# A change to a kernel

A Trainium2 kernel in raw Bass for eight cores. Each change is traced through the code before it is run; then its result is given, and at the end why.

## The inputs

From the reference program:

~~~python
kernel_name = 'mk_sandwich_d1_jaxref_1024_d296aa'
def setup_inputs(seed: int = 0):
    np.random.seed(seed)
    _w = jnp.asarray
    def _L0_attn_setup():
        import jax, jax.numpy as jnp
        import numpy as np
        D = 1024
        H = 16
        S = 2048
        B = 2
        LN_EPS = 1e-05
        key = jax.random.key(seed)
        ks = jax.random.split(key, 8)
        x = jax.random.normal(ks[0], (B, S, D), dtype=jnp.float32)
        W_w = jax.random.normal(ks[1], (3 * D, D), dtype=jnp.float32) * 0.02
        W_b = jnp.zeros((3 * D,), dtype=jnp.float32)
        proj_w = jax.random.normal(ks[2], (D, D), dtype=jnp.float32) * 0.02
        proj_b = jnp.zeros((D,), dtype=jnp.float32)
        ln_g = jnp.ones((D,), dtype=jnp.float32)
        ln_b = jnp.zeros((D,), dtype=jnp.float32)
        rpb = jax.random.normal(ks[3], (2 * S - 1, H), dtype=jnp.float32)
        return {'x': x, 'W_w': W_w, 'W_b': W_b, 'proj_w': proj_w, 'proj_b': proj_b, 'ln_g': ln_g, 'ln_b': ln_b, 'rpb': rpb}
    _L0_attn_in = _L0_attn_setup()
    def _L0_ffn_setup():
        import jax, jax.numpy as jnp
        import numpy as np
        HIDDEN = 1024
        INNER = 4096
        def _weight_quant(w):
            scale = 1.0 / jnp.clip(jnp.mean(jnp.abs(w)), 1e-05)
            wq = jnp.clip(jnp.round(w * scale), -1.0, 1.0) / scale
            return w + jax.lax.stop_gradient(wq - w)
        def _act_quant(x):
            scale = 127.0 / jnp.clip(jnp.max(jnp.abs(x), axis=-1, keepdims=True), 1e-05)
            xq = jnp.clip(jnp.round(x * scale), -128.0, 127.0) / scale
            return x + jax.lax.stop_gradient(xq - x)
        def _bitlinear(x, w):
            return jnp.einsum('bsi,oi->bso', _act_quant(x), _weight_quant(w))
        key = jax.random.key(seed)
        k0, k1, k2, k3 = jax.random.split(key, 4)
        x = jax.random.normal(k0, (4, 2048, HIDDEN), dtype=jnp.float32)
        w_gate = jax.random.normal(k1, (INNER, HIDDEN), dtype=jnp.float32) / np.sqrt(HIDDEN)
        w_up = jax.random.normal(k2, (INNER, HIDDEN), dtype=jnp.float32) / np.sqrt(HIDDEN)
        w_down = jax.random.normal(k3, (HIDDEN, INNER), dtype=jnp.float32) / np.sqrt(INNER)
        return {'x': x, 'w_gate': w_gate, 'w_up': w_up, 'w_down': w_down}
    _L0_ffn_in = _L0_ffn_setup()
    _d = {
        "L0_attn_x": _L0_attn_in["x"],
        "L0_attn_W_w": _L0_attn_in["W_w"],
        "L0_attn_W_b": _L0_attn_in["W_b"],
        "L0_attn_proj_w": _L0_attn_in["proj_w"],
        "L0_attn_proj_b": _L0_attn_in["proj_b"],
        "L0_attn_ln_g": _L0_attn_in["ln_g"],
        "L0_attn_ln_b": _L0_attn_in["ln_b"],
        "L0_attn_rpb": _L0_attn_in["rpb"],
        "L0_ffn_w_gate": _L0_ffn_in["w_gate"],
        "L0_ffn_w_up": _L0_ffn_in["w_up"],
        "L0_ffn_w_down": _L0_ffn_in["w_down"],
    }
    _x0 = _d["L0_attn_x"]
    _d["L0_attn_x"] = jax.random.normal(jax.random.fold_in(jax.random.key(seed), 1), (8, 2048, 1024), dtype=_x0.dtype)
    del _x0
    return _d
~~~

## The kernel

This version passes the check below. Parts that the changes do not touch are left out, as marked.

~~~python
import numpy as np
from contextlib import ExitStack
import concourse.bass as bass
import concourse.mybir as mybir
from concourse.ap import AP
from concourse.bass_utils import run_bass_kernel_spmd
from concourse.alu_op_type import AluOpType
F32 = mybir.dt.float32
BF16 = mybir.dt.bfloat16
F8 = mybir.dt.float8e4
I32 = mybir.dt.int32
AF = mybir.ActivationFunctionType
AX = mybir.AxisListType
OP = AluOpType
D = 1024
H = 16
INNER = 4096
S = 2048
NT = S // 128
NP = H // 2
R = 2 * S - 1
NEG = -1.0e30
GROUPS = [(hp, qd, kt) for hp in range(NP) for qd in range(4) for kt in range(4 * qd + 4)]
NG = len(GROUPS)
PER_PAIR = NG // NP
LAG = 2
def first_of_quarter(gg):
    return GROUPS[gg][2] == 0
def last_of_quarter(gg):
    return GROUPS[gg][2] == 4 * GROUPS[gg][1] + 3
def quarter_of(gg):
    return GROUPS[gg][0] * 4 + GROUPS[gg][1]
def end_of_quarter(q):
    return PER_PAIR * (q // 4) + (4, 12, 24, 40)[q % 4]
def columns(gg):
    _, qd, kt = GROUPS[gg]
    j = max(0, kt - 4 * qd)
# ... lines 38 to 44 stand in the diff
def units_by(gg):
    return U_EARLY + (NU - U_EARLY) * _COLS[gg + 1] // _COLS[NG]
def group_of_unit(u):
    return min(gg for gg in range(NG) if units_by(gg) > u)
def small_uses():
    order, at = [], {}
    for f in range(4):
        order += [("q", 0, f), ("k", 0, f)]
    ready = {m: group_of_unit(32 * (UNITS.index(("sum", m)) + 1) - 1) + 4 for m in range(3)}
    for gg in range(NG):
        if last_of_quarter(gg):
            hp, qd, _ = GROUPS[gg]
            at[gg] = len(order)
# ... lines 58 to 64 stand in the diff
    return order, at
SMALL, SMALL_AT = small_uses()
def small_index(kind, a, b):
    return SMALL.index((kind, a, b))
class Own:
    def __init__(self, sem):
        self.sem = sem
        self.n = 0
    def inc(self, ins):
        self.n += 1
        ins.then_inc(self.sem, 1)
    def wait(self, E):
        E.wait_ge(self.sem, self.n)
def build():
    nc = bass.Bass("TRN2", target_bir_lowering=False)
# ... lines 80 to 86 stand in the diff
    projb_row = din("projb_row", [1, D])
    lng_row = din("lng_row", [1, D])
    lnb_row = din("lnb_row", [1, D])
    rpbmt = din("rpbmt", [H * R])
    wgT = din("wgT", [D, INNER])
# ... lines 92 to 98 stand in the diff
    wu_dram = nc.dram_tensor("wu_q", [D, INNER], F8, kind="Internal").ap()
    wd_dram = nc.dram_tensor("wd_q", [INNER, D], F8, kind="Internal").ap()
    st = ExitStack()
    with st:
        def sem(nm):
            return st.enter_context(nc.semaphore(nm))
# ... lines 105 to 118 stand in the diff
                                                 sem("v_mv2"), sem("p_rs2"))
        v_x1, v_mv3, p_rs3, v_sx, a_xi, v_xq = (sem("v_x1"), sem("v_mv3"), sem("p_rs3"), sem("v_sx"),
                                                sem("a_xi"), sem("v_xq"))
        t_tr, a_tr = sem("t_tr"), sem("a_tr")
        t_gu, a_silu, v_prod, v_sg, a_gi, v_gq = (sem("t_gu"), sem("a_silu"), sem("v_prod"), sem("v_sg"),
                                                  sem("a_gi"), sem("v_gq"))
        v_mvo, p_rso, a_o, p_fin, s_out = sem("v_mvo"), sem("p_rso"), sem("a_o"), sem("p_fin"), sem("s_out")
        place, offset = {}, {}
        def region(start, parts):
            for nm, shape, dt, size in parts:
                n = size * int(np.prod(shape[1:]))
                start = (start + 31) // 32 * 32
                place[nm] = nc.alloc_sbuf_tensor_at(nm, shape, dt, offset=start)
                offset[nm] = start
# ... lines 133 to 139 stand in the diff
            ("wsum", [128, 3], F32, 4), ("mw", [128, 3], F32, 4), ("th", [128, 3], F32, 4), ("nth", [128, 3], F32, 4),
            ("mv1", [128, 2], F32, 4), ("rs1", [128, 1], F32, 4), ("mv2", [128, 2], F32, 4), ("rs2", [128, 1], F32, 4),
# ... lines 142 to 145 left out
        e1 = region(e0, [("oT", [128, NP, S], BF16, 2), ("wproj_bf", [128, 8, D], BF16, 2)])
        e2 = region(e1, [("wg_sb", [128, 8, INNER], F8, 1)])
# ... lines 148 to 157 stand in the diff
                         ("x1b", [128, 3, D], F32, 4), ("xq_tm", [128, D], BF16, 2), ("xq_fm", [128, 2, 8, 128], BF16, 2),
                         ("gu", [128, INNER], F32, 4), ("g_act", [128, 2, 512], BF16, 2), ("gq_tm", [128, 2, D], BF16, 2),
                         ("gq_fm", [128, 32, 128], BF16, 2), ("ob", [128, D], F32, 4),
# ... lines 161 to 164 left out
        (id_bf, j_bf, ones_bf, ones_f, wb_sb, wbq_sb, neghalf, mask_sb) = (place[n] for n in (
            "id_bf", "j_bf", "ones_bf", "ones_f", "wb_sb", "wbq_sb", "neghalf", "mask_sb"))
        (mvx, rsx, nbx, st6, wacc, wsum, mw, th, nth) = (place[n] for n in (
            "mvx", "rsx", "nbx", "st6", "wacc", "wsum", "mw", "th", "nth"))
        (mv1, rs1, mv2, rs2, mv3, rs3, c2, sx, rsg, rsu) = (place[n] for n in (
            "mv1", "rs1", "mv2", "rs2", "mv3", "rs3", "c2", "sx", "rsg", "rsu"))
        (mx, mg, sg, rsd, mvo, rso, bo, to) = (place[n] for n in ("mx", "mg", "sg", "rsd", "mvo", "rso", "bo", "to"))
        (oT, wproj_bf, wg_sb, x_sb, wv_bf, xn_fm, wu_sb, v_sb, k_sb, w2) = (place[n] for n in (
            "oT", "wproj_bf", "wg_sb", "x_sb", "wv_bf", "xn_fm", "wu_sb", "v_sb", "k_sb", "w2"))
        (p_sb, wqk_bf, osb, rec, chunk, c1, stage, xn_bf, bv_bc) = (place[n] for n in (
            "p_sb", "wqk_bf", "osb", "rec", "chunk", "c1", "stage", "xn_bf", "bv_bc"))
# ... lines 176 to 180 left out
        with ExitStack() as m:
            ps_v = [psum(m, f"ps_v{i}", [128, D]) for i in range(2)]
            ps_tr = [psum(m, f"ps_tr{i}", [128, D], BF16) for i in range(2)]
            ps_sm = [psum(m, f"ps_sm{i}", [128, 512]) for i in range(2)]
        with ExitStack() as m:
            ps_s = [psum(m, f"ps_s{i}", [128, 2, 512]) for i in range(2)]
            ps_o = psum(m, "ps_o", [128, 512])
            ps_den = psum(m, "ps_den", [128, 512])
        with ExitStack() as m:
            ps_g = [psum(m, f"ps_g{i}", [128, 512]) for i in range(2)]
            ps_u = [psum(m, f"ps_u{i}", [128, 512]) for i in range(2)]
            ps_dn = psum(m, "ps_dn", [128, D])
            ps_pj = psum(m, "ps_pj", [128, 512])
# ... lines 194 to 199 stand in the diff
            return u - 128
        def row_block(mat, i):
            if mat == 2:
# ... lines 203 to 208 left out
        def sync_program(E):
            for t in range(4):
                E.dma_start(out=x_sb[:, t, :], in_=x_in[t * 128:(t + 1) * 128, :]).then_inc(l_x[t], 16)
            E.dma_start(out=wb_sb[:], in_=wb_pc).then_inc(l_const, 16)
            E.dma_start(out=mask_sb[:], in_=mask_in).then_inc(l_const, 16)
            E.dma_start(out=bv_bc[:], in_=AP(wbv_row.tensor, 0, [[0, 128], [1, D]])).then_inc(l_bv, 16)
# ... lines 215 to 258 stand in the diff
            E.dma_start(out=b_bc[:], in_=AP(lnb_row.tensor, 0, [[0, 128], [1, D]])).then_inc(l_bc, 16)
            def load_down(pi):
# ... lines 261 to 284 left out
            store_out(NT - 1)
            E.wait_ge(s_out, 16 * NT)
# ... lines 287 to 308 stand in the diff
                own.inc(E.tensor_scalar(rsx[:, t:t + 1], mvx[:, t, 1:2], 1e-5, None, OP.add))
                own.wait(E)
                own.inc(E.tensor_tensor(rsx[:, t:t + 1], rsx[:, t:t + 1], neghalf[:], OP.pow))
                own.wait(E)
# ... lines 313 to 330 stand in the diff
                own.wait(E)
                E.tensor_tensor(rs[:], rs[:], neghalf[:], OP.pow).then_inc(done, 1)
            def rstd_out(t):
                E.wait_ge(v_mvo, t + 1)
                own.inc(E.tensor_tensor(to[:], mvo[:, 1:2], rsd[:, t:t + 1], OP.mult))
                own.wait(E)
                own.inc(E.tensor_tensor(to[:], to[:], rsd[:, t:t + 1], OP.mult))
                own.wait(E)
                own.inc(E.tensor_scalar(to[:], to[:], 1e-5, None, OP.add))
                own.wait(E)
                own.inc(E.tensor_tensor(to[:], to[:], neghalf[:], OP.pow))
                own.wait(E)
                own.inc(E.tensor_tensor(rso[:], to[:], rsd[:, t:t + 1], OP.mult))
                own.wait(E)
                own.inc(E.tensor_tensor(to[:], mvo[:, 0:1], rso[:], OP.mult))
                own.wait(E)
                E.tensor_tensor(bo[:], c2[:, t:t + 1], to[:], OP.subtract).then_inc(p_rso, 1)
            def add_residual(t):
                E.wait_ge(a_o, t + 1)
                E.tensor_tensor(ob[:], ob[:], x1b[:, t % 3, :], OP.add).then_inc(p_fin, 1)
            def add_bias(t):
                if t < NT:
                    E.wait_ge(a_xpb, t + 1)
                    E.tensor_tensor(yb[:], yb[:], pb_bc[:], OP.add).then_inc(p_xpb, 1)
            E.wait_ge(l_bc, 48)
            add_bias(0)
            for t in range(-1, NT + 2):
# ... lines 358 to 360 left out
                if t + 1 < NT:
                    rstd(t + 1, mv1, rs1, v_mv1, p_rs1)
                    rstd(t + 1, mv2, rs2, v_mv2, p_rs2)
# ... lines 364 to 370 stand in the diff
                if t >= 2:
                    E.wait_ge(a_xtr, t - 1)
                for c in range(8):
                    mm = E.transpose(ps_tr[t % 2][:, c * 128:(c + 1) * 128], xn_bf[:, t % 2, c * 128:(c + 1) * 128], id_bf[:])
                mm.then_inc(t_xtr, 1)
            def values(t):
                if t == 0:
                    E.wait_ge(l_wv, 16 * 8)
# ... lines 379 to 381 left out
                for kc in range(8):
                    for fh in range(2):
                        mm = E.matmul(ps_v[t % 2][:, fh * 512:(fh + 1) * 512], xn_fm[:, kc, t * 128:(t + 1) * 128],
                                      wv_bf[:, kc, fh * 512:(fh + 1) * 512], start=(kc == 0), stop=(kc == 7))
                mm.then_inc(t_v, 1)
# ... lines 387 to 402 stand in the diff
                transpose_x(t)
                if t >= 4 and t % 4 == 0:
# ... lines 405 to 412 left out
            def scores(gg):
                hp, qd, kt = GROUPS[gg]
                n, j = columns(gg)
                q0 = qd * 512 + j
                b0 = q0 - kt * 128
                if gg < 2:
                    E.wait_ge(v_v, NT)
# ... lines 420 to 434 stand in the diff
                quarter = quarter_of(gg)
                E.wait_ge(a_exp, gg + 1)
                if kt == 0:
                    if quarter == 0:
# ... lines 439 to 453 stand in the diff
                if gg >= LAG:
                    weigh_values(gg - LAG)
                    if last_of_quarter(gg - LAG):
                        for n in SMALL_AT[gg - LAG]:
                            small(n)
            def project(t, fh):
# ... lines 460 to 462 left out
                for hp in range(NP):
                    mm = E.matmul(ps_pj[:], oT[:, hp, t * 128:(t + 1) * 128], wproj_bf[:, hp, fh * 512:(fh + 1) * 512],
                                  start=(hp == 0), stop=(hp == NP - 1))
                mm.then_inc(t_pj, 1)
            def transpose_xq(t):
                E.wait_ge(v_xq, t + 1)
                E.wait_ge(a_tr, place_xq(t))
                for c in range(8):
                    mm = E.transpose(ps_t3[:, c * 128:(c + 1) * 128], xq_tm[:, c * 128:(c + 1) * 128], id_bf[:])
                mm.then_inc(t_tr, 1)
            def transpose_gu(t, j):
                E.wait_ge(v_gq, 4 * t + j + 1)
                E.wait_ge(a_tr, place_gu(t, j))
                for c in range(8):
                    mm = E.transpose(ps_t3[:, c * 128:(c + 1) * 128], gq_tm[:, j % 2, c * 128:(c + 1) * 128], id_bf[:])
                mm.then_inc(t_tr, 1)
            def gate_up(t, k):
# ... lines 480 to 488 left out
                for kc in range(8):
                    mm = E.matmul(ps_u[k % 2][:], xq_fm[:, t % 2, kc, :], wu_sb[:, kc, k * 512:(k + 1) * 512],
                                  start=(kc == 0), stop=(kc == 7))
                mm.then_inc(t_gu, 1)
            def down(t, i):
# ... lines 494 to 498 left out
                for kc in range(4 * i, 4 * i + 4):
                    for fh in range(2):
                        mm = E.matmul(ps_dn[:, fh * 512:(fh + 1) * 512], gq_fm[:, kc, :],
                                      wd_sb[:, pi % 4, kc - 4 * i, fh * 512:(fh + 1) * 512],
# ... lines 503 to 510 stand in the diff
            E.wait_ge(l_wu, 32)
# ... lines 512 to 518 stand in the diff
                        gate_up(t, k)
# ... lines 520 to 528 left out
        def vector_program(E):
            own = Own(v_own)
            E.memset(ones_f[:], 1.0)
            E.memset(ones_bf[:], 1.0).then_inc(v_set, 1)
            def stats_x(t):
# ... lines 534 to 536 left out
                own.wait(E)
                E.bn_aggr(mvx[:, t, :], st6[:, t % 2, :]).then_inc(v_mvx, 1)
            def norm_x(t):
# ... lines 540 to 542 left out
                E.tensor_scalar(xn_bf[:, t % 2, :], x_sb[:, t % 4, :], mvx[:, t, 0:1], rsx[:, t:t + 1],
                                OP.subtract, OP.mult).then_inc(v_xn, 1)
            def keep_values(t):
                E.wait_ge(t_v, t + 1)
# ... lines 547 to 596 stand in the diff
                    stats_x(t + 1)
# ... lines 598 to 644 stand in the diff
                if fh == 0:
                    E.wait_ge(p_xpb, t + 1)
                E.tensor_tensor(yb[:, cols], ps_pj[:], yb[:, cols], OP.add).then_inc(v_y, 1)
            def row_stats(of, mv, done):
                E.bn_stats(st6[:, 0, 0:6], of[:, 0:512])
                own.inc(E.bn_stats(st6[:, 0, 6:12], of[:, 512:1024]))
                own.wait(E)
# ... lines 652 to 655 left out
            def norm_y(t):
                E.wait_ge(p_rs1, t + 1)
                own.inc(E.scalar_tensor_tensor(yb[:], yb[:], mv1[:, 0:1], g_bc[:], OP.subtract, OP.mult))
                own.wait(E)
                own.inc(E.scalar_tensor_tensor(yb[:], yb[:], rs1[:], b_bc[:], OP.mult, OP.add))
                own.wait(E)
                row_stats(yb, mv2, v_mv2)
            def residual(t):
# ... lines 664 to 668 left out
                E.scalar_tensor_tensor(x1b[:, t % 3, :], yb[:], rs2[:], xr[:], OP.mult, OP.add).then_inc(v_x1, 1)
                E.wait_ge(v_x1, t + 1)
                row_stats(x1b[:, t % 3, :], mv3, v_mv3)
            def scale_x1(t):
# ... lines 673 to 675 left out
                own.wait(E)
                own.inc(E.reduce_max(s1, yb[:], axis=AX.X, apply_absolute_value=True))
                own.wait(E)
                own.inc(E.tensor_scalar(s1, s1, 1e-5, None, OP.max))
                own.wait(E)
                E.scalar_tensor_tensor(rsg[:, t:t + 1], s1, 1.0 / 127.0, mw[:, 0:1], OP.mult, OP.mult)
                own.inc(E.scalar_tensor_tensor(rsu[:, t:t + 1], s1, 1.0 / 127.0, mw[:, 1:2], OP.mult, OP.mult))
                own.wait(E)
                own.inc(E.reciprocal(s1, s1))
                own.wait(E)
                E.tensor_scalar(s1, s1, 127.0, None, OP.mult).then_inc(v_sx, 1)
# ... lines 687 to 691 left out
            def product(t, k):
# ... lines 693 to 695 left out
                E.tensor_tensor(gu[:, k * 512:(k + 1) * 512], g_act[:, k % 2, :], ps_u[k % 2][:], OP.mult).then_inc(v_prod, 1)
# ... lines 697 to 701 left out
            def scale_gu(t):
                own.wait(E)
                own.inc(E.reduce_max(mg[:, 0:1], mx[:, t % 2, :], axis=AX.X))
                own.wait(E)
                own.inc(E.tensor_scalar(mg[:, 1:2], mg[:, 0:1], rsu[:, t:t + 1], 1e-5, OP.mult, OP.max))
                own.wait(E)
                E.scalar_tensor_tensor(rsd[:, t:t + 1], mg[:, 1:2], 1.0 / 127.0, mw[:, 2:3], OP.mult, OP.mult)
                own.inc(E.reciprocal(mg[:, 0:1], mg[:, 1:2]))
                own.wait(E)
                E.scalar_tensor_tensor(sg[:, t:t + 1], mg[:, 0:1], 127.0, rsu[:, t:t + 1], OP.mult, OP.mult).then_inc(v_sg, 1)
# ... lines 712 to 731 left out
            for t in range(NT + 2):
# ... lines 733 to 769 left out
                if t < NT:
# ... lines 771 to 773 left out
                    round_gu(t, 0)
# ... lines 775 to 802 stand in the diff
                E.wait_ge(l_xr, 16 * (t + 1))
                if t:
                    E.wait_ge(v_xq, t)
                E.activation(yb[:], xr[:], AF.Identity, bias=nbx[:, t:t + 1], scale=rsx[:, t:t + 1]).then_inc(a_xpb, 1)
            def integers_x(t):
                E.wait_ge(v_sx, t + 1)
                E.activation(yb_i[:], yb[:], AF.Identity, scale=sx[:, t:t + 1]).then_inc(a_xi, 1)
# ... lines 810 to 821 left out
            def silu(t, k):
# ... lines 823 to 826 left out
                E.activation(g_act[:, k % 2, :], ps_g[k % 2][:], AF.Silu, scale=rsg[:, t:t + 1]).then_inc(a_silu, 1)
            def integers_gu(t, j):
                if j == 0:
                    E.wait_ge(v_sg, t + 1)
                cols = slice(j * 1024, (j + 1) * 1024)
                E.activation(gu_i[:, cols], gu[:, cols], AF.Identity, scale=sg[:, t:t + 1]).then_inc(a_gi, 1)
            def scale_out(t):
# ... lines 834 to 836 left out
                E.activation(ob[:], ps_dn[:], AF.Identity, bias=bo[:], scale=rso[:]).then_inc(a_o, 1)
# ... lines 838 to 862 left out
        with nc.Block() as block:
            @block.tensor
            def _(E):
                tensor_program(E)
            @block.vector
            def _(E):
                vector_program(E)
            @block.scalar
            def _(E):
                scalar_program(E)
            @block.gpsimd
            def _(E):
                gpsimd_program(E)
            @block.sync
            def _(E):
# ... lines 878 to 880 left out
def _host_inputs(L0_attn_W_w, L0_attn_W_b, L0_attn_proj_w, L0_attn_proj_b,
                 L0_attn_ln_g, L0_attn_ln_b, L0_attn_rpb,
                 L0_ffn_w_gate, L0_ffn_w_up, L0_ffn_w_down):
    f = np.asarray
    Ww = f(L0_attn_W_w, dtype=np.float32)
# ... lines 886 to 892 stand in the diff
        "projb_row": np.ascontiguousarray(f(L0_attn_proj_b, dtype=np.float32).reshape(1, 1024)),
        "lng_row": np.ascontiguousarray(f(L0_attn_ln_g, dtype=np.float32).reshape(1, 1024)),
        "lnb_row": np.ascontiguousarray(f(L0_attn_ln_b, dtype=np.float32).reshape(1, 1024)),
        "rpbmt": np.ascontiguousarray(rpb[::-1, :].T).reshape(-1),
        "wgT": np.ascontiguousarray(f(L0_ffn_w_gate, dtype=np.float32).T),
# ... lines 898 to 906 stand in the diff
           L0_attn_ln_g, L0_attn_ln_b, L0_attn_rpb, L0_ffn_w_gate, L0_ffn_w_up,
           L0_ffn_w_down):
    x = np.asarray(L0_attn_x, dtype=np.float32)
# ... lines 910 to 923 left out
~~~

## The check

Each version is built for the chip and then run in the instruction-level simulator with its race detector on. The run must end, and the outputs must be finite and agree with the reference within bounds. A version can fail by a data race, a semaphore race, a deadlock, NaN or inf, wrong values, a read of memory that it has not written, or a refusal by the build. The simulator fills memory that was never written with NaN and refuses most reads of bytes that still belong to an earlier tile.

## Change 1, to the kernel above

~~~diff
--- before.py
+++ after.py
@@ -38,7 +38,7 @@
     return 512 - 128 * j, 128 * j
 UNITS = [("sum", 0), ("sum", 1), ("sum", 2), ("quant", 0), ("quant", 1), ("quant", 2)]
 NU = 32 * len(UNITS)
-U_EARLY = 8
+U_EARLY = 10
 _COLS = [0]
 for _g in range(NG):
     _COLS.append(_COLS[-1] + columns(_g)[0])
@@ -58,7 +58,7 @@
             if hp + 1 < NP:
                 order += [("q", hp + 1, qd), ("k", hp + 1, qd)]
             for m in range(3):
-                if m in ready and gg >= ready[m]:
+                if m in ready and gg >= ready[m] + 8:
                     order.append(("mean", m, 0))
                     del ready[m]
             at[gg] = range(at[gg], len(order))
@@ -80,7 +80,8 @@
     def din(name, shape):
         return nc.dram_tensor(name, shape, F32, kind="ExternalInput").ap()
     x_in = din("x", [S, D])
-    wqkvT = din("wqkvT", [D, 3 * D])
+    wqk = din("wqk", [NP, 128, 2 * D])
+    wvT = din("wvT", [D, D])
     wb_pc = din("wb_pc", [128, 24])
     wbv_row = din("wbv_row", [1, D])
     wprojT = din("wprojT", [D, D])
@@ -92,7 +93,7 @@
     wuT = din("wuT", [D, INNER])
     wdT = din("wdT", [INNER, D])
     id_in = din("id_in", [128, 128])
-    j_in = din("j_in", [128, 128])
+    j_in = din("j_in", [128, 64])
     mask_in = din("mask_in", [128, 128])
     out = nc.dram_tensor("out", [S, D], F32, kind="ExternalOutput").ap()
     rpb_dram = nc.dram_tensor("rpb_bf", [H * R], BF16, kind="Internal").ap()
@@ -105,14 +106,15 @@
         def sems(nm, n):
             return [sem(nm + str(i)) for i in range(n)]
         v_own, a_own, p_own = sem("v_own"), sem("a_own"), sem("p_own")
-        l_const, l_constp, v_set, l_bv, l_rpb = sem("l_const"), sem("l_constp"), sem("v_set"), sem("l_bv"), sem("l_rpb")
+        l_const, l_id, l_j, v_set, l_bv, l_rpb = (sem("l_const"), sem("l_id"), sem("l_j"), sem("v_set"), sem("l_bv"),
+                                                  sem("l_rpb"))
         l_x, v_mvx, p_rsx, v_xn = sems("l_x", 4), sem("v_mvx"), sem("p_rsx"), sem("v_xn")
         t_xtr, a_xtr, l_wv, t_v, v_v = sem("t_xtr"), sem("a_xtr"), sem("l_wv"), sem("t_v"), sem("v_v")
-        l_wqk, t_sm, v_sm = sem("l_wqk"), sem("t_sm"), sem("v_sm")
-        l_w2, v_w2 = sems("l_w2", 2), sem("v_w2")
-        t_s, a_exp, t_pv, a_ln, a_rec, v_osb, v_o = (sem("t_s"), sem("a_exp"), sem("t_pv"), sem("a_ln"),
-                                                     sem("a_rec"), sem("v_osb"), sem("v_o"))
-        l_ch, v_wu, v_wsum, s_st = sems("l_ch", 3), sem("v_wu"), sem("v_wsum"), sems("s_st", 4)
+        l_wqk, t_sm, a_sm, v_mean = sems("l_wqk", 2), sem("t_sm"), sem("a_sm"), sem("v_mean")
+        l_w2, p_w2 = sems("l_w2", 2), sem("p_w2")
+        t_s, a_exp, t_pv, a_ln, a_rec, a_osb, p_o = (sem("t_s"), sem("a_exp"), sem("t_pv"), sem("a_ln"),
+                                                     sem("a_rec"), sem("a_osb"), sem("p_o"))
+        l_ch, v_wu, v_wsum, v_c1, s_st = sems("l_ch", 4), sem("v_wu"), sem("v_wsum"), sem("v_c1"), sems("s_st", 2)
         l_wp, l_wu, l_wd, t_wd = sem("l_wp"), sem("l_wu"), sems("l_wd", 4), sem("t_wd")
         l_bc, l_xr, a_xpb, p_xpb = sem("l_bc"), sem("l_xr"), sem("a_xpb"), sem("p_xpb")
         t_pj, v_y, v_mv1, p_rs1, v_mv2, p_rs2 = (sem("t_pj"), sem("v_y"), sem("v_mv1"), sem("p_rs1"),
@@ -133,7 +135,7 @@
                 start += n
             return start
         e0 = region(16512, [
-            ("id_bf", [128, 128], BF16, 2), ("j_bf", [128, 128], BF16, 2), ("ones_bf", [128, 64], BF16, 2),
+            ("id_bf", [128, 128], BF16, 2), ("j_bf", [128, 64], BF16, 2), ("ones_bf", [128, 64], BF16, 2),
             ("ones_f", [128, 128], F32, 4), ("wb_sb", [128, 24], F32, 4), ("wbq_sb", [128, 8], F32, 4),
             ("neghalf", [128, 1], F32, 4), ("mvx", [128, NT, 2], F32, 4), ("rsx", [128, NT], F32, 4),
             ("nbx", [128, NT], F32, 4), ("st6", [128, 2, 12], F32, 4), ("wacc", [128, 3, 32], F32, 4),
@@ -148,10 +150,10 @@
         region(e1, [("x_sb", [128, 4, D], F32, 4), ("wv_bf", [128, 8, D], BF16, 2)])
         e3 = region(e2, [("xn_fm", [128, 8, S], BF16, 2)])
         region(e2, [("wu_sb", [128, 8, INNER], F8, 1)])
-        e4 = region(e3, [("v_sb", [128, NT, D], BF16, 2), ("k_sb", [128, 2, S], BF16, 2), ("w2", [128, 2, 2, S], BF16, 2)])
-        e5 = region(e4, [("p_sb", [128, 4, 2, 512], BF16, 2), ("wqk_bf", [128, 2, 8, 128], BF16, 2),
-                         ("osb", [128, 512], F32, 4), ("rec", [128, 512], F32, 4), ("chunk", [128, 3, D], F32, 4),
-                         ("c1", [128, D], BF16, 2), ("stage", [128, 4, D], F8, 1)])
+        e4 = region(e3, [("v_sb", [128, NT, D], BF16, 2), ("k_sb", [128, 2, S], BF16, 2), ("w2", [128, 2, S + 64], BF16, 2)])
+        e5 = region(e4, [("p_sb", [128, 3, 2, 512], BF16, 2), ("wqk_bf", [128, 2, 2, 8, 128], BF16, 2),
+                         ("osb", [128, 512], F32, 4), ("rec", [128, 512], F32, 4), ("chunk", [128, 4, D], F32, 4),
+                         ("c1", [128, 2, D], BF16, 2), ("stage", [128, 2, D], F8, 1)])
         region(e4, [("xn_bf", [128, 2, D], BF16, 2), ("bv_bc", [128, D], F32, 4)])
         e6 = region(e5, [("mask_sb", [128, 128], F32, 4)])
         e7 = region(e3, [("wd_sb", [128, 4, 4, D], F8, 1), ("xr", [128, D], F32, 4), ("yb", [128, D], F32, 4),
@@ -194,6 +196,11 @@
             ps_t3 = psum(m, "ps_t3", [128, D], BF16)
         NSMALL = len(SMALL)
         LAST_QK = max(n for n in range(NSMALL) if SMALL[n][0] != "mean")
+        def small_taken(E, n):
+            if SMALL[n][0] == "mean":
+                E.wait_ge(v_mean, sum(1 for i in range(n + 1) if SMALL[i][0] == "mean"))
+            else:
+                E.wait_ge(a_sm, sum(1 for i in range(n + 1) if SMALL[i][0] != "mean"))
         def unit(u):
             return UNITS[u // 32] + (u % 32,)
         def staged(u):
@@ -215,44 +222,44 @@
             def load_block(u):
                 _, mat, i = unit(u)
                 at, step = row_block(mat, i)
-                if u >= 3:
-                    E.wait_ge(v_wu, u - 2)
-                E.dma_start(out=chunk[:, u % 3, :], in_=AP((wgT, wuT, wdT)[mat].tensor, at, [[step, 128], [1, 1024]])
-                            ).then_inc(l_ch[u % 3], 16)
+                if u >= 4:
+                    E.wait_ge(v_wu, u - 3)
+                E.dma_start(out=chunk[:, u % 4, :], in_=AP((wgT, wuT, wdT)[mat].tensor, at, [[step, 128], [1, 1024]])
+                            ).then_inc(l_ch[u % 4], 16)
             for t in range(4, NT):
                 E.wait_ge(v_xn, t - 3)
                 E.dma_start(out=x_sb[:, t % 4, :], in_=x_in[t * 128:(t + 1) * 128, :]).then_inc(l_x[t % 4], 16)
-                if 6 <= t <= 8:
-                    load_block(t - 6)
+                if 4 <= t <= 7:
+                    load_block(t - 4)
             def store_block(u):
                 _, mat, i = unit(u)
                 at, step = row_block(mat, i)
                 k = staged(u)
                 E.wait_ge(v_wu, u + 1)
                 E.dma_start(out=AP((None, wu_dram, wd_dram)[mat].tensor, at, [[step, 128], [1, 1024]]),
-                            in_=stage[:, k % 4, :]).then_inc(s_st[k % 4], 16)
+                            in_=stage[:, k % 2, :]).then_inc(s_st[k % 2], 16)
             def load_up():
                 E.wait_ge(t_sm, LAST_QK + 1)
-                for i in range(4):
-                    E.wait_ge(s_st[i], 16 * 8)
+                for i in range(2):
+                    E.wait_ge(s_st[i], 16 * 16)
                 for i in range(2):
                     E.dma_start(out=wu_sb[:, 4 * i:4 * i + 4, :],
                                 in_=AP(wu_dram.tensor, i * 512 * INNER, [[INNER, 128], [128 * INNER, 4], [1, INNER]])
                                 ).then_inc(l_wu, 16)
             up_at = max(160, min(u for u in range(NU) if u >= U_EARLY and group_of_unit(u) >= PER_PAIR * (NP - 1) + LAG))
             for u in range(NU):
-                if u >= 3:
+                if u >= 4:
                     load_block(u)
-                if u - 3 >= 128:
-                    store_block(u - 3)
+                if u - 4 >= 128:
+                    store_block(u - 4)
                 if u == up_at:
                     load_up()
-            for u in range(NU - 3, NU):
+            for u in range(NU - 4, NU):
                 store_block(u)
             E.wait_ge(t_pv, NG)
-            E.wait_ge(v_o, 4 * NP)
-            for i in range(4):
-                E.wait_ge(s_st[i], 16 * 16)
+            E.wait_ge(p_o, 4 * NP)
+            for i in range(2):
+                E.wait_ge(s_st[i], 16 * 32)
             E.dma_start(out=xr[:], in_=x_in[0:128, :]).then_inc(l_xr, 16)
             E.dma_start(out=pb_bc[:], in_=AP(projb_row.tensor, 0, [[0, 128], [1, D]])).then_inc(l_bc, 16)
             E.dma_start(out=g_bc[:], in_=AP(lng_row.tensor, 0, [[0, 128], [1, D]])).then_inc(l_bc, 16)
@@ -287,22 +294,25 @@
         def gpsimd_program(E):
             own = Own(p_own)
             def load_qk(hp):
-                for s in range(2):
-                    E.dma_start(out=wqk_bf[:, s, :, :],
-                                in_=AP(wqkvT.tensor, s * D + hp * 128, [[3 * D, 128], [128 * 3 * D, 8], [1, 128]])
-                                ).then_inc(l_wqk, 16)
+                E.dma_start(out=wqk_bf[:, hp % 2, :, :, :].rearrange("p a b c -> p (a b c)"), in_=wqk[hp, :, :]
+                            ).then_inc(l_wqk[hp % 2], 16)
             def load_bias(hp):
                 for s in range(2):
-                    E.dma_start(out=w2[:, hp % 2, s, :],
-                                in_=AP(rpb_dram.tensor, (2 * hp + s) * R + S - 128, [[1, 128], [1, S]])
+                    E.dma_start(out=w2[64 * s:64 * s + 64, hp % 2, :],
+                                in_=AP(rpb_dram.tensor, (2 * hp + s) * R + S - 128, [[1, 64], [1, S + 64]])
                                 ).then_inc(l_w2[hp % 2], 16)
-            E.dma_start(out=id_bf[:], in_=id_in).then_inc(l_constp, 16)
+            def mask_bias(hp):
+                E.wait_ge(l_w2[hp % 2], 32 * (hp // 2 + 1))
+                if hp == 0:
+                    E.wait_ge(l_const, 32)
+                E.tensor_tensor(w2[:, hp % 2, 0:128], w2[:, hp % 2, 0:128], mask_sb[:], OP.add).then_inc(p_w2, 1)
+            E.dma_start(out=id_bf[:], in_=id_in).then_inc(l_id, 16)
             load_qk(0)
             for kc in range(8):
-                E.dma_start(out=wv_bf[:, kc, :], in_=AP(wqkvT.tensor, kc * 128 * 3 * D + 2 * D, [[3 * D, 128], [1, D]])
-                            ).then_inc(l_wv, 16)
-            E.dma_start(out=j_bf[:], in_=j_in).then_inc(l_constp, 16)
+                E.dma_start(out=wv_bf[:, kc, :], in_=wvT[kc * 128:(kc + 1) * 128, :]).then_inc(l_wv, 16)
+            E.dma_start(out=j_bf[:], in_=j_in).then_inc(l_j, 16)
             E.dma_start(out=rpb_dram, in_=rpbmt).then_inc(l_rpb, 16)
+            load_qk(1)
             E.memset(neghalf[:], -0.5)
             for t in range(NT):
                 E.wait_ge(v_mvx, t + 1)
@@ -313,18 +323,30 @@
                 own.inc(E.tensor_scalar(nbx[:, t:t + 1], mvx[:, t, 0:1], -1.0, None, OP.mult))
                 own.wait(E)
                 E.tensor_tensor(nbx[:, t:t + 1], nbx[:, t:t + 1], rsx[:, t:t + 1], OP.mult).then_inc(p_rsx, 1)
+            def normalize(quarter):
+                hp, qd = divmod(quarter, 4)
+                E.wait_ge(a_osb, quarter + 1)
+                E.wait_ge(a_rec, quarter + 1)
+                E.tensor_tensor(oT[:, hp, qd * 512:(qd + 1) * 512], osb[:], rec[:], OP.mult).then_inc(p_o, 1)
             E.wait_ge(l_rpb, 16)
             load_bias(0)
             load_bias(1)
-            for hp in range(1, NP):
-                E.wait_ge(t_sm, small_index("k", hp - 1, 3) + 1)
-                load_qk(hp)
-                if hp + 1 < NP:
-                    E.wait_ge(t_s, PER_PAIR * hp)
-                    load_bias(hp + 1)
-                if hp == 1:
-                    E.dma_start(out=wproj_bf[:], in_=AP(wprojT.tensor, 0, [[D, 128], [128 * D, 8], [1, D]])
-                                ).then_inc(l_wp, 16)
+            mask_bias(0)
+            mask_bias(1)
+            E.wait_ge(t_sm, small_index("k", 0, 3) + 1)
+            load_qk(2)
+            E.dma_start(out=wproj_bf[:], in_=AP(wprojT.tensor, 0, [[D, 128], [128 * D, 8], [1, D]])).then_inc(l_wp, 16)
+            for hp in range(NP):
+                for qd in range(4):
+                    normalize(4 * hp + qd)
+                    if qd == 1 and hp >= 1 and hp + 1 < NP:
+                        mask_bias(hp + 1)
+                if hp + 2 < NP:
+                    E.wait_ge(t_s, PER_PAIR * (hp + 1))
+                    load_bias(hp + 2)
+                if hp + 3 < NP:
+                    E.wait_ge(t_sm, small_index("k", hp + 1, 3) + 1)
+                    load_qk(hp + 3)
             def rstd(n, mv, rs, got, done):
                 E.wait_ge(got, n + 1)
                 own.inc(E.tensor_scalar(rs[:], mv[:, 1:2], 1e-5, None, OP.add))
@@ -364,7 +386,7 @@
                     rstd(t + 1, mv3, rs3, v_mv3, p_rs3)
                     add_bias(t + 2)
         def tensor_program(E):
-            E.wait_ge(l_constp, 32)
+            E.wait_ge(l_id, 16)
             E.wait_ge(v_set, 1)
             def transpose_x(t):
                 E.wait_ge(v_xn, t + 1)
@@ -387,16 +409,16 @@
             def small(n):
                 kind, a, f = SMALL[n]
                 if n >= 2:
-                    E.wait_ge(v_sm, n - 1)
+                    small_taken(E, n - 2)
                 if kind == "mean":
                     E.wait_ge(v_wsum, a + 1)
                     E.matmul(ps_sm[n % 2][:, 0:1], ones_f[:], wsum[:, a:a + 1], start=True, stop=True).then_inc(t_sm, 1)
                     return
                 if a == 0:
                     E.wait_ge(a_xtr, 4 * f + 4)
-                E.wait_ge(l_wqk, 32 * (a + 1))
+                E.wait_ge(l_wqk[a % 2], 16 * (a // 2 + 1))
                 for kc in range(8):
-                    mm = E.matmul(ps_sm[n % 2][:], wqk_bf[:, "qk".index(kind), kc, :],
+                    mm = E.matmul(ps_sm[n % 2][:], wqk_bf[:, a % 2, "qk".index(kind), kc, :],
                                   xn_fm[:, kc, f * 512:(f + 1) * 512], start=(kc == 0), stop=(kc == 7))
                 mm.then_inc(t_sm, 1)
             for t in range(NT):
@@ -420,15 +442,21 @@
                 else:
                     E.wait_ge(a_exp, gg - 1)
                 if first_of_quarter(gg):
-                    E.wait_ge(v_sm, small_index("k", hp, qd) + 1)
+                    small_taken(E, small_index("k", hp, qd))
                     if qd == 0:
-                        E.wait_ge(v_w2, hp + 1)
-                for s in range(2):
-                    E.matmul(ps_s[gg % 2][:, s, 0:n], k_sb[64 * s:64 * s + 64, hp % 2, kt * 128:(kt + 1) * 128],
-                             oT[64 * s:64 * s + 64, hp, q0:q0 + n], start=True, stop=False)
-                for s in range(2):
-                    mm = E.matmul(ps_s[gg % 2][:, s, 0:n], j_bf[:], w2[:, hp % 2, s, b0:b0 + n], start=False, stop=True)
-                mm.then_inc(t_s, 1)
+                        E.wait_ge(p_w2, hp + 1)
+                def dots(s, start):
+                    return E.matmul(ps_s[gg % 2][:, s, 0:n], k_sb[64 * s:64 * s + 64, hp % 2, kt * 128:(kt + 1) * 128],
+                                    oT[64 * s:64 * s + 64, hp, q0:q0 + n], start=start, stop=not start)
+                def bias(s, start):
+                    for c in range(2):
+                        E.matmul(ps_s[gg % 2][64 * c:64 * c + 64, s, 0:n], j_bf[64 * s:64 * s + 64, :],
+                                 w2[64 * s:64 * s + 64, hp % 2, b0 + 64 - 64 * c:b0 + 64 - 64 * c + n],
+                                 start=start, stop=not start)
+                dots(0, True)
+                bias(1, True)
+                bias(0, False)
+                dots(1, False).then_inc(t_s, 1)
             def weigh_values(gg):
                 hp, qd, kt = GROUPS[gg]
                 n, j = columns(gg)
@@ -439,15 +467,16 @@
                         E.wait_ge(a_xtr, NT)
                     else:
                         E.wait_ge(a_ln, quarter)
-                        E.wait_ge(v_osb, quarter)
+                        E.wait_ge(a_osb, quarter)
                 first, last = kt == 0, kt == 4 * qd + 3
                 for s in range(2):
                     E.matmul(ps_o[64 * s:64 * s + 64, j:512], v_sb[:, kt, hp * 128 + 64 * s:hp * 128 + 64 * s + 64],
-                             p_sb[:, gg % 4, s, 0:n], start=first, stop=last)
+                             p_sb[:, gg % 3, s, 0:n], start=first, stop=last)
                 for s in range(2):
-                    mm = E.matmul(ps_den[64 * s:64 * s + 64, j:512], ones_bf[:], p_sb[:, gg % 4, s, 0:n],
+                    mm = E.matmul(ps_den[64 * s:64 * s + 64, j:512], ones_bf[:], p_sb[:, gg % 3, s, 0:n],
                                   start=first, stop=last)
                 mm.then_inc(t_pv, 1)
+            E.wait_ge(l_j, 16)
             for gg in range(NG + LAG):
                 if gg < NG:
                     scores(gg)
@@ -503,8 +532,9 @@
                                       start=(kc == 0), stop=(kc == 31))
                 mm.then_inc(t_wd, 1)
             E.wait_ge(l_wp, 16)
-            E.wait_ge(v_o, 4 * NP)
-            E.wait_ge(v_sm, NSMALL)
+            E.wait_ge(p_o, 4 * NP)
+            for n in range(NSMALL - 2, NSMALL):
+                small_taken(E, n)
             project(0, 0)
             project(0, 1)
             transpose_xq(0)
@@ -512,7 +542,7 @@
             E.wait_ge(v_wu, NU)
             E.wait_ge(a_exp, NG)
             E.wait_ge(a_ln, 4 * NP)
-            E.wait_ge(v_osb, 4 * NP)
+            E.wait_ge(a_osb, 4 * NP)
             for t in range(NT + 1):
                 for k in range(8):
                     if t < NT:
@@ -547,50 +577,54 @@
                 if t == 0:
                     E.wait_ge(l_bv, 16)
                 E.tensor_tensor(v_sb[:, t, :], ps_v[t % 2][:], bv_bc[:], OP.add).then_inc(v_v, 1)
-            def keep_small(n):
-                kind, a, f = SMALL[n]
+            def mean_of(mat):
+                n = small_index("mean", mat, 0)
                 E.wait_ge(t_sm, n + 1)
-                if kind == "mean":
-                    own.inc(E.tensor_scalar(mw[:, a:a + 1], ps_sm[n % 2][:, 0:1], 1.0 / float(D * INNER), 1e-5,
-                                            OP.mult, OP.max))
-                    own.wait(E)
-                    E.tensor_scalar(th[:, a:a + 1], mw[:, a:a + 1], 0.5, None, OP.mult)
-                    own.inc(E.tensor_scalar(nth[:, a:a + 1], mw[:, a:a + 1], -0.5, None, OP.mult))
-                    own.wait(E)
-                    E.wait_ge(v_sm, n)
-                    E.tensor_scalar(mg[:, 0:1], mw[:, a:a + 1], 1.0, None, OP.mult).then_inc(v_sm, 1)
-                    return
-                cols = slice(f * 512, (f + 1) * 512)
-                if kind == "q":
-                    E.tensor_scalar(oT[:, a, cols], ps_sm[n % 2][:], 1.0 / 32.0, wbq_sb[:, a:a + 1],
-                                    OP.mult, OP.add).then_inc(v_sm, 1)
-                else:
-                    if a >= 2:
-                        E.wait_ge(t_s, PER_PAIR * (a - 1))
-                    E.tensor_scalar(k_sb[:, a % 2, cols], ps_sm[n % 2][:], wb_sb[:, 8 + a:9 + a], None, OP.add
-                                    ).then_inc(v_sm, 1)
-            def weight_unit(u):
-                kind, mat, i = unit(u)
-                E.wait_ge(l_ch[u % 3], 16 * (u // 3 + 1))
-                if kind == "sum":
-                    E.tensor_reduce(wacc[:, mat, i:i + 1], chunk[:, u % 3, :], AX.X, OP.add,
-                                    apply_absolute_value=True).then_inc(v_wu, 1)
-                    if i == 31:
-                        E.wait_ge(v_wu, u + 1)
-                        E.tensor_reduce(wsum[:, mat:mat + 1], wacc[:, mat, :], AX.X, OP.add).then_inc(v_wsum, 1)
-                    return
-                own.inc(E.tensor_scalar(c1[:], chunk[:, u % 3, :], nth[:, mat:mat + 1], None, OP.is_lt))
-                own.wait(E)
+                own.inc(E.tensor_scalar(mw[:, mat:mat + 1], ps_sm[n % 2][:, 0:1], 1.0 / float(D * INNER), 1e-5,
+                                        OP.mult, OP.max))
+                own.wait(E)
+                E.tensor_scalar(th[:, mat:mat + 1], mw[:, mat:mat + 1], 0.5, None, OP.mult)
+                E.tensor_scalar(nth[:, mat:mat + 1], mw[:, mat:mat + 1], -0.5, None, OP.mult).then_inc(v_mean, 1)
+                E.wait_ge(v_mean, mat + 1)
+            def sum_block(u):
+                _, mat, i = unit(u)
+                E.wait_ge(l_ch[u % 4], 16 * (u // 4 + 1))
+                E.tensor_reduce(wacc[:, mat, i:i + 1], chunk[:, u % 4, :], AX.X, OP.add,
+                                apply_absolute_value=True).then_inc(v_wu, 1)
+                if i == 31:
+                    E.wait_ge(v_wu, u + 1)
+                    E.tensor_reduce(wsum[:, mat:mat + 1], wacc[:, mat, :], AX.X, OP.add).then_inc(v_wsum, 1)
+            def below(u):
+                _, mat, i = unit(u)
+                k = u - 96
+                if i == 0:
+                    mean_of(mat)
+                E.wait_ge(l_ch[u % 4], 16 * (u // 4 + 1))
+                if k >= 2:
+                    E.wait_ge(v_wu, u - 1)
+                E.tensor_scalar(c1[:, k % 2, :], chunk[:, u % 4, :], nth[:, mat:mat + 1], None, OP.is_lt).then_inc(v_c1, 1)
+            def ternary(u):
+                _, mat, i = unit(u)
+                k = u - 96
+                E.wait_ge(v_c1, k + 1)
                 if mat == 0:
                     dst = wg_sb[:, i // 4, (i % 4) * 1024:(i % 4) * 1024 + 1024]
                 else:
-                    k = staged(u)
-                    dst = stage[:, k % 4, :]
-                    if k >= 4:
-                        E.wait_ge(s_st[k % 4], 16 * (k // 4))
-                E.scalar_tensor_tensor(dst, chunk[:, u % 3, :], th[:, mat:mat + 1], c1[:], OP.is_gt, OP.subtract,
+                    j = staged(u)
+                    dst = stage[:, j % 2, :]
+                    if j >= 2:
+                        E.wait_ge(s_st[j % 2], 16 * (j // 2))
+                E.scalar_tensor_tensor(dst, chunk[:, u % 4, :], th[:, mat:mat + 1], c1[:, k % 2, :], OP.is_gt, OP.subtract,
                                        saturate=False).then_inc(v_wu, 1)
-                E.wait_ge(v_wu, u + 1)
+            def weight_unit(u):
+                if u < 96:
+                    sum_block(u)
+                    return
+                below(u)
+                if u > 96:
+                    ternary(u - 1)
+                if u == NU - 1:
+                    ternary(u)
             stats_x(0)
             for t in range(NT):
                 if t + 1 < NT:
@@ -598,47 +632,15 @@
                 norm_x(t)
                 if t == 0:
                     E.wait_ge(l_const, 32)
-                    E.tensor_scalar(wbq_sb[:], wb_sb[:, 0:8], 1.0 / 32.0, None, OP.mult)
-                if t >= 5 and t % 4 == 1:
-                    keep_small(2 * (t // 4 - 1))
-                    keep_small(2 * (t // 4 - 1) + 1)
+                    E.tensor_scalar(wbq_sb[:], wb_sb[:, 0:8], 1.0 / 32.0, None, OP.mult).then_inc(v_set, 1)
                 if t >= 5:
                     keep_values(t - 5)
                 if t >= NT - U_EARLY:
                     weight_unit(t - (NT - U_EARLY))
-            keep_small(6)
-            keep_small(7)
             for t in range(NT - 5, NT):
                 keep_values(t)
-            def bias_rows(hp):
-                E.wait_ge(l_w2[hp % 2], 32 * (hp // 2 + 1))
-                E.tensor_tensor(w2[:, hp % 2, 0, 0:128], w2[:, hp % 2, 0, 0:128], mask_sb[:], OP.add)
-                E.tensor_tensor(w2[:, hp % 2, 1, 0:128], w2[:, hp % 2, 1, 0:128], mask_sb[:], OP.add).then_inc(v_w2, 1)
-            def take_output(quarter):
-                E.wait_ge(t_pv, end_of_quarter(quarter))
-                if quarter:
-                    E.wait_ge(v_o, quarter)
-                E.tensor_copy(osb[:], ps_o[:]).then_inc(v_osb, 1)
-            def normalize(quarter):
-                hp, qd = divmod(quarter, 4)
-                E.wait_ge(v_osb, quarter + 1)
-                E.wait_ge(a_rec, quarter + 1)
-                E.tensor_tensor(oT[:, hp, qd * 512:(qd + 1) * 512], osb[:], rec[:], OP.mult).then_inc(v_o, 1)
-            bias_rows(0)
-            units_done = U_EARLY
-            for gg in range(NG + LAG):
-                if gg >= LAG and last_of_quarter(gg - LAG):
-                    quarter = quarter_of(gg - LAG)
-                    take_output(quarter)
-                    for n in SMALL_AT[gg - LAG]:
-                        keep_small(n)
-                    normalize(quarter)
-                    if quarter % 4 == 1 and quarter // 4 + 1 < NP:
-                        bias_rows(quarter // 4 + 1)
-                if gg < NG:
-                    for u in range(units_done, units_by(gg)):
-                        weight_unit(u)
-                    units_done = max(units_done, units_by(gg))
+            for u in range(U_EARLY, NU):
+                weight_unit(u)
             def add_proj(t, fh):
                 cols = slice(fh * 512, (fh + 1) * 512)
                 E.wait_ge(t_pj, 2 * t + fh + 1)
@@ -775,28 +777,50 @@
                     round_gu(t, 1)
         def scalar_program(E):
             own = Own(a_own)
+            def keep_small(n):
+                kind, a, f = SMALL[n]
+                E.wait_ge(t_sm, n + 1)
+                cols = slice(f * 512, (f + 1) * 512)
+                if kind == "q":
+                    E.activation(oT[:, a, cols], ps_sm[n % 2][:], AF.Identity, bias=wbq_sb[:, a:a + 1], scale=1.0 / 32.0
+                                 ).then_inc(a_sm, 1)
+                elif kind == "k":
+                    if a >= 2:
+                        E.wait_ge(t_s, PER_PAIR * (a - 1))
+                    E.activation(k_sb[:, a % 2, cols], ps_sm[n % 2][:], AF.Identity, bias=wb_sb[:, 8 + a:9 + a], scale=1.0
+                                 ).then_inc(a_sm, 1)
             for t in range(NT):
                 E.wait_ge(t_xtr, t + 1)
                 E.activation(xn_fm[:, :, t * 128:(t + 1) * 128], ps_tr[t % 2][:].rearrange("p (a b) -> p a b", a=8),
                              AF.Identity, scale=1.0).then_inc(a_xtr, 1)
+                if t == 3:
+                    E.wait_ge(v_set, 2)
+                if t >= 4 and t % 4 == 0:
+                    keep_small(2 * (t // 4 - 1))
+                    keep_small(2 * (t // 4 - 1) + 1)
+            keep_small(6)
+            keep_small(7)
             def exp_scores(gg):
                 n, _ = columns(gg)
                 E.wait_ge(t_s, gg + 1)
-                if gg >= 4:
-                    E.wait_ge(t_pv, gg - 3)
-                E.activation(p_sb[:, gg % 4, :, 0:n], ps_s[gg % 2][:, :, 0:n], AF.Exp, scale=1.0).then_inc(a_exp, 1)
-            def reciprocal_sums(quarter):
+                if gg >= 3:
+                    E.wait_ge(t_pv, gg - 2)
+                E.activation(p_sb[:, gg % 3, :, 0:n], ps_s[gg % 2][:, :, 0:n], AF.Exp, scale=1.0).then_inc(a_exp, 1)
+            def take_output(quarter):
                 E.wait_ge(t_pv, end_of_quarter(quarter))
                 if quarter:
-                    E.wait_ge(v_o, quarter)
+                    E.wait_ge(p_o, quarter)
                 E.activation(rec[:], ps_den[:], AF.Ln, scale=1.0).then_inc(a_ln, 1)
+                E.activation(osb[:], ps_o[:], AF.Identity, scale=1.0).then_inc(a_osb, 1)
                 E.wait_ge(a_ln, quarter + 1)
                 E.activation(rec[:], rec[:], AF.Exp, scale=-1.0).then_inc(a_rec, 1)
             for gg in range(NG + LAG):
                 if gg < NG:
                     exp_scores(gg)
                 if gg >= LAG and last_of_quarter(gg - LAG):
-                    reciprocal_sums(quarter_of(gg - LAG))
+                    take_output(quarter_of(gg - LAG))
+                    for n in SMALL_AT[gg - LAG]:
+                        keep_small(n)
             def norm_of_x(t):
                 if t >= NT:
                     return
@@ -886,7 +910,8 @@
     Wb = f(L0_attn_W_b, dtype=np.float32)
     rpb = f(L0_attn_rpb, dtype=np.float32)
     shared = {
-        "wqkvT": np.ascontiguousarray(Ww.T),
+        "wqk": np.ascontiguousarray(Ww[0:2048].reshape(2, 8, 128, 8, 128).transpose(1, 4, 0, 3, 2)).reshape(8, 128, 2048),
+        "wvT": np.ascontiguousarray(Ww[2048:3072].T),
         "wb_pc": np.ascontiguousarray(Wb.reshape(24, 128).T),
         "wbv_row": np.ascontiguousarray(Wb[2048:3072].reshape(1, 1024)),
         "wprojT": np.ascontiguousarray(f(L0_attn_proj_w, dtype=np.float32).T),
@@ -898,9 +923,9 @@
         "wuT": np.ascontiguousarray(f(L0_ffn_w_up, dtype=np.float32).T),
         "wdT": np.ascontiguousarray(f(L0_ffn_w_down, dtype=np.float32).T),
         "id_in": np.eye(128, dtype=np.float32),
-        "j_in": np.eye(128, dtype=np.float32)[::-1].copy(),
+        "j_in": np.concatenate([np.eye(64, dtype=np.float32)[::-1]] * 2, axis=0).copy(),
     }
-    m = np.arange(128)[:, None] + np.arange(128)[None, :]
+    m = np.arange(128)[:, None] % 64 + np.arange(128)[None, :]
     shared["mask_in"] = np.where(m <= 126, np.float32(NEG), np.float32(0.0))
     return shared
 def kernel(L0_attn_x, L0_attn_W_w, L0_attn_W_b, L0_attn_proj_w, L0_attn_proj_b,
~~~

### Trace

1. The hunks in order.
- `U_EARLY` goes from 8 to 10, and the threshold for scheduling a mean gains 8 groups.
- DRAM inputs: `wqk` and `wvT` replace `wqkvT`; `j_in` becomes [128, 64].
- Semaphores: `l_id`, `l_j`, `l_wqk` as two, `a_sm`, `v_mean`, `p_w2`, `a_osb`, `p_o`, four `l_ch`, `v_c1`, two `s_st`.
- SBUF: `w2` [128,2,S+64], `p_sb` 3 slots, `wqk_bf` 2 slots, `chunk` 4 slots, `c1` 2, `stage` 2.
- `small_taken` waits on `v_mean` or `a_sm`.
- Sync: the chunk ring becomes 4, early loads move to `4 <= t <= 7`, stores lag by 4.
- GpSimd: pair loads, `mask_bias` and `normalize`.
- Tensor: bias through 64-row matmuls, `dots`/`bias` order, ring 3.
- Vector: split weight units, no attention work, a plain loop over units.
- Scalar: takes q/k copies and `osb`.
- Host: packed `wqk`, half-size `j_in`, mask modulo 64.

2. Does SBUF space grow? Bytes per partition: `j_bf` −128, `w2` 16384 to 8448 (−7936), `p_sb` −2048, `wqk_bf` +4096, `chunk` +4096, `c1` +2048, `stage` −2048. The net is −1920, so space is no concern.

3. Is the half-size bias right? Row r of half s holds `rpb[base + r + b]`. The output at partition 64c+m takes row 63−m at column b0+64−64c+x, which gives base+127−(64c+m)+b0+x, the old index. The largest column end is 1536+64+512 = 2112 = S+64. The largest DRAM offset within a head is 1920+63+2111 = 4094, the last of R = 4095. The mask r+b ≤ 126 touches columns below 128, where `mask_bias` writes. These values hold.

4. Do the score matmuls meet the row-tile rule? The Trainium skill's page on PSUM says two TensorE writes from different row tiles must not hit one bank at once. `dots(0)` and `bias(0)` read partitions 0-63 and write bank s=0; `dots(1)` and `bias(1)` read 64-127 and write bank s=1. Each bank has a single row tile. For s=1 the first writes are `bias(1, True)` to quadrants 0-1 and then 2-3, each clearing its own quadrants, after which `dots(1, False)` adds on all 128. For s=0 `dots` starts and both bias halves add. The groups are well formed.

5. Is `p_sb` with three slots safe? `exp_scores(gg)` waits `t_pv >= gg - 2`, so group gg−3, the slot's last reader, has finished. On TensorE that weighing is in iteration gg−1, ahead of any wait on exp gg. No cycle there.

6. `osb` and `rec`: `take_output` waits `p_o >= quarter` before rewriting them, `normalize` waits `a_osb` and `a_rec`, and the next `weigh_values` waits `a_ln` and `a_osb` before overwriting the banks. Those waits order the handover of `osb` and `rec` between ScalarE and GpSimd. GpSimd reads only SBUF here, and `mask_bias` is published through `p_w2`.

7. Weight ring in the steady state. `load_block(u)` waits `v_wu >= u - 3`, so unit u−4, the last user of slot u%4, is done, with its `below` before it. `below(u)` waits `v_wu >= u - 1` before it rewrites `c1` slot k%2, which `ternary(u-2)` read. `ternary` waits `v_c1` and, for `stage`, `s_st[j % 2] >= 16 * (j // 2)`. The steady state is ordered.

8. Early units, where `U_EARLY` matters. VectorE's loop has `if t >= NT - U_EARLY: weight_unit(t - (NT - U_EARLY))`, so unit 0 now runs at t=6, unit 3 at t=9, unit 4 at t=10, unit 9 at t=15. Sync's first loop loads chunks only `if 4 <= t <= 7: load_block(t - 4)`, meaning units 0 to 3. Unit 4 comes only from the later `for u in range(NU): if u >= 4: load_block(u)`, after the x loop has ended. Can that loop end before VectorE needs unit 4?

9. Values for step 8. Sync at t waits `E.wait_ge(v_xn, t - 3)`: t=4 waits 1, t=7 waits 4, t=13 waits 10, t=14 waits 11, t=15 waits 12. `v_xn` rises once per `norm_x`, the only printed increment. VectorE at t=10 runs `stats_x(11)`, `norm_x(10)` (v_xn = 11), `keep_values(5)`, then `weight_unit(4)`. Since 4 < 96 it goes to `sum_block(4)`, which begins `E.wait_ge(l_ch[u % 4], 16 * (u // 4 + 1))`: `l_ch[0] >= 32`. Load 0 gave only 16.

10. What can raise `l_ch[0]` to 32? Only `load_block(4)` on Sync. Sync stands at t=15, waiting for v_xn = 12. The twelfth increment comes from `norm_x(11)`, which VectorE issues at t=11, behind the `l_ch[0]` wait in its own stream. Sync waits for VectorE and VectorE for Sync.

11. Does the old version share this cycle? There unit 0 ran at t=8, and three units were loaded early, so the first unit past them, unit 3, ran at t=11, after `norm_x(11)` had been issued. Sync could then pass its wait for 12 and load unit 3. The margin was exactly zero. The change adds one early slot but starts units two iterations sooner, so the first unlocked unit now meets VectorE at t=10, one `norm_x` short. Timing cannot help, as every wait is on a program position.

12. Could an unseen line feed it? The Sync code from the x loop to the unit loop is printed in the hunk without a gap, and `sum_block`, `weight_unit` and the loop over t are all printed too. The omitted lines inside `norm_x` are its own head and add nothing to `l_ch[0]`.

13. Later places, briefly. `mean_of(0)` at unit 96 needs TensorE's mean matmul, whose attention work no longer depends on VectorE beyond `v_v`, and `small_taken` for a mean needs only `v_mean`. `load_up` follows `load_block(up_at)` with up_at ≥ 160, so unit 160's mean can be taken first. No further cycle shows, and none of it would be reached.

14. Weighing: layouts, ring reuse and PSUM groups hold. The stall of steps 9 and 10 is certain on every schedule and falls within the normalisation phase, before any score is computed. The forecast is a deadlock: VectorE held at `sum_block(4)` on `l_ch[0] >= 32`, Sync held at t=15 on `v_xn >= 12`.

Verdict before the run: it deadlocks (chance of passing: 3 in 100).

### Result

The version failed with a data race.

~~~text
RaceCondition: Single-core race (core 0)
WRITE(bv_bc_95) without proper synchronization with prior op WRITE(wqk_bf_88) that updates l_wqk0 to 16, but this WRITE only waited on l_wqk0 >= 0. Both are SDMA packets (numbered per (queue, engine) ring, over the whole run, in the order their producers registered them): prior is packets on SWDGE queue 0 (qPoolDynamic) engines 0,1,2,3,4,5,6,7,8,9,10,11,12,13,14,15 (#1 on engine 0); current is packets on HWDGE queue of SP (qSPDynamicHW) engines 0,1,2,3,4,5,6,7,8,9,10,11,12,13,14,15 (#6 on engine 0): different DMA queues, and nothing but a waited semaphore orders packets across queues. Remedy:  [cut]
Prior Instruction I-14543 :  PL DMACopy out=[dt.bfloat16@wqk_bf_88_set:[[4096, 128], [1, 2048]]] in=[dt.float32@wqk_set:[[2048, 128], [1, 2048]]] queue=qPoolDynamic mode=Copy oob_is_err=True cce_op=AluOpType.bypass single_packet=False ant_dge_precooked=False  update:S[l_wqk0]+=16
Current Instruction I-15322 :  SP DMACopy out=[dt.float32@bv_bc_95_set:[[1024, 128], [1, 1024]]] in=[dt.float32@wbv_row_set:[[0, 128], [1, 1024]]] queue=qSPDynamicHW mode=Copy oob_is_err=True cce_op=AluOpType.bypass single_packet=False ant_dge_precooked=True  update:S[l_bv]+=16
~~~

## Trying a fix

The message says that Sync's DMA into `bv_bc` is unordered with GpSimd's `load_qk(0)` into `wqk_bf`; its remedy is cut. Both regions start at e4. `bv_bc` follows 4096 bytes of `xn_bf`, so it fills e4+4096 to e4+8192. Shrinking `p_sb` from four slots to three moved `wqk_bf` from e4+8192 to e4+6144, 2048 bytes into `bv_bc`. Step 2 checked only the total. The early DMAs need disjoint bytes. Placing `osb` before `wqk_bf` restores e4+8192. Separately, steps 9 and 10 hold: `sum_block(4)` waits for a load behind Sync's wait for `norm_x(11)`. Loads 4 to 9 must enter the x loop, which keeps `U_EARLY = 10`.

~~~diff
--- before.py
+++ after.py
@@ -152,6 +152,6 @@
         region(e2, [("wu_sb", [128, 8, INNER], F8, 1)])
         e4 = region(e3, [("v_sb", [128, NT, D], BF16, 2), ("k_sb", [128, 2, S], BF16, 2), ("w2", [128, 2, S + 64], BF16, 2)])
-        e5 = region(e4, [("p_sb", [128, 3, 2, 512], BF16, 2), ("wqk_bf", [128, 2, 2, 8, 128], BF16, 2),
-                         ("osb", [128, 512], F32, 4), ("rec", [128, 512], F32, 4), ("chunk", [128, 4, D], F32, 4),
+        e5 = region(e4, [("p_sb", [128, 3, 2, 512], BF16, 2), ("osb", [128, 512], F32, 4),
+                         ("wqk_bf", [128, 2, 2, 8, 128], BF16, 2), ("rec", [128, 512], F32, 4), ("chunk", [128, 4, D], F32, 4),
                          ("c1", [128, 2, D], BF16, 2), ("stage", [128, 2, D], F8, 1)])
         region(e4, [("xn_bf", [128, 2, D], BF16, 2), ("bv_bc", [128, D], F32, 4)])
@@ -232,4 +232,6 @@
                 if 4 <= t <= 7:
                     load_block(t - 4)
+                elif t >= 10:
+                    load_block(t - 6)
             def store_block(u):
                 _, mat, i = unit(u)
@@ -249,5 +251,5 @@
             up_at = max(160, min(u for u in range(NU) if u >= U_EARLY and group_of_unit(u) >= PER_PAIR * (NP - 1) + LAG))
             for u in range(NU):
-                if u >= 4:
+                if u >= U_EARLY:
                     load_block(u)
                 if u - 4 >= 128:
~~~

`osb` now covers the last 2048 bytes of `bv_bc`, but it is first written after `t_pv`, which follows `v_v >= NT`; the space total is unchanged. Sync at t >= 10 waits `v_wu >= t - 9`, which VectorE reaches in iteration t-4, needing nothing later than x tile t-3. Units 4 to 9 are each loaded once, and the later loop starts at 10. The main risk is another fault in the attention or down phase that never ran. Chance of passing: 79 in 100.

The patched version passed the check.

The run confirms the new layout and the longer x loop together, not on a chip. The layout hunk cures the race. No run tested the deadlock or its hunks alone. "Loads 4 to 9 must enter the x loop" is too wide: unit 5 runs at t=11, after `norm_x(11)`, so load 4 alone was needed. All buffers stay, but x loads 11 to 15 now follow `v_wu` waits. `U_EARLY = 8` would also break the cycle.

## Why change 1 failed

Buffers of two regions that begin at one offset must not share bytes while both are in use; here the two loads into the shared bytes also ran on different DMA queues with no wait between them. The two `region(e4, ...)` lists decide it. Before the change, the fourth `p_sb` slot kept the weights clear of the bias.

A chip would be harmed too: both buffers are needed together, so whichever load lands last spoils the other's data. The order on a chip was not run.

The trace in hindsight. Step 2 went wrong: "The net is −1920, so space is no concern." It summed sizes, with correct numbers, and took a smaller total to be safe. It never worked out the start offsets, though the printed hunk shows both region lines. Step 5 checked the slots of `p_sb` but not what its shrinking moved, and step 14's claim that "layouts, ring reuse and PSUM groups hold" fails on the layouts for the same reason.

The deadlock of steps 8 to 10 recounts correctly, but the race ended the run first, so it was not the failure met first. The patched version does not have it: its x loop loads units 0 to 9, and the later loop starts its loads at unit `U_EARLY`, which is 10.

Step 13 is also too wide in saying that TensorE's attention work depends on VectorE no further than `v_v`. The mean matmul waits for `v_wsum`, and the `small` two places after a mean, which can be a q or k projection, waits for `v_mean` through `small_taken(E, n - 2)`. No cycle comes of it in the patched version, which keeps these waits.

To carry over. When a buffer shrinks in a hand-placed region that overlays another, recompute the start of each later buffer and compare it with the overlay's live buffers, especially those loaded early by DMAs on different queues with no wait between them.
